# A change to a kernel

A Trainium2 kernel in raw Bass. Each change is traced through the code before it is run; then its result is given, and at the end why.

## The inputs

The reference program's inputs, by name, type and shape:

~~~text
L0_attn_u: float32 [4, 2048, 512]
L0_attn_W_omega: float32 [64, 512]
L0_attn_b_omega: float32 [64]
L0_attn_W_zeta: float32 [64, 512]
L0_attn_b_zeta: float32 [64]
L0_attn_W_B: float32 [128, 512]
L0_attn_b_B: float32 [128]
L0_attn_C: float32 [512, 128]
L0_attn_D_mat: float32 [512, 512]
L0_ffn_W_r: float32 [512, 512]
L0_ffn_W_k: float32 [512, 512]
L0_ffn_W_v: float32 [512, 512]
L0_ffn_mu_r: float32 [512]
L0_ffn_mu_k: float32 [512]
L0_c: float32 [4, 512]
L0_wmod: float32 [512, 3072]
~~~

## The kernel

This version passes the check below. Parts that the changes do not touch are left out, as marked.

~~~python
from contextlib import ExitStack
import numpy as np
import concourse.bass as bass
from concourse import mybir
F32 = mybir.dt.float32
F32R = mybir.dt.float32r
ALU = mybir.AluOpType
ACT = mybir.ActivationFunctionType
B, T, D, M = 4, 2048, 512, 64
P = 128
KC = D // P
CHUNK, UNIT, HALF = 512, 256, 256
CPB = T // CHUNK
UPB = T // UNIT
NCHUNK, NUNIT = B * CPB, B * UPB
TPU, TPC = UNIT // P, CHUNK // P
TOP = 4
DT, OMEGA_MIN, OMEGA_MAX, EPS, GATE_MIN = 0.01, 1e-4, 100.0, 1e-5, 0.25
EXP_CAP = 1e30
A_K, A_R, B_K, B_R, FIRST_K, FIRST_R, SHIFT, NTAB = 0, 4, 8, 12, 16, 20, 24, 28
STEP_ZETA, STEP_OMEGA, STEP_RECIPROCAL = 1, 3, 5
STEP_PREFIX = STEP_RECIPROCAL + 11 + 4 * (TOP - 1) + 5 * ((HALF >> TOP).bit_length() - 1)
STEP_ROOTS = STEP_PREFIX + 6
STEPS = STEP_ROOTS + 2 * (TOP - 1) + 5
EDGES = 2 + 3 * (UPB - 1)
WARM = (20, 8)
def build(nc, d):
    ctx = ExitStack()
    with ctx:
        def sb(name, shape, dt=F32):
            return ctx.enter_context(nc.sbuf_tensor(name, shape, dt))
        def sem(name):
            return ctx.enter_context(nc.semaphore(name))
# ... lines 34 to 78 left out
        with nc.sbuf_tensor("stage_mix", [P, 2, KC, D], F32) as stage_mix:
            pass
        mixs = [[sb(f"mix_{n}_{w}", [P, KC, UNIT], F32R) for w in ("hi", "lo")] for n in "kr"]
        with nc.sbuf_tensor("stage_kk", [P, KC, D], F32) as stage_kk:
            pass
        kks = [sb(f"kk_{m}", [P, KC, UNIT], F32R) for m in ("hi", "lo")]
        with nc.sbuf_tensor("stage_out", [P, KC, D], F32) as stage_out:
# ... lines 86 to 104 left out
        STAGE = {"sa": x2_a, "ca": x2_b, "proj": kk[:, :, :].rearrange("p a (c t) -> p (a c) t", c=2),
                 "wd": stage_out, "wc": xs, "ga": x2_a, "gb": mix_place, "cb": stage_mix[:, 1], "sb": mix_place,
                 "wk": stage_mix[:, 0], "wr": x2_b, "wv": stage_kk}
        def banks(name):
            return ctx.enter_context(nc.psum_tensor(name, [P, 2, 512], F32))
        ps_kr, ps_tv, ps_pt, ps_cd = banks("ps_kr"), banks("ps_tv"), banks("ps_pt"), banks("ps_cd")
        s_c = sem("s_c")
        s_const = sem("s_const")
# ... lines 113 to 143 left out
        s_h_hi, s_h_lo = sem("s_h_hi"), sem("s_h_lo")
        s_p = sem("s_p")
        s_pev = sem("s_pev")
        s_wexp = sem("s_wexp")
# ... lines 148 to 179 left out
        def mod_piece(v):
            return d["wmod"][:, v * D:(v + 1) * D].rearrange("(k p) n -> p k n", p=P)
        def weight_piece(name):
            return d[name].rearrange("(k p) n -> p k n", p=P)
        f0_rows = f0[0:B, :, :, :].rearrange("p q i t -> p q (i t)")
        ROW = {"sa": f0_rows[:, 0, :], "ca": f0_rows[:, 1, :], "cb": f0_rows[:, 1, :], "sb": rt[0:B, 0, :]}
        MOD_PART = {"sa": 0, "ca": 1, "ga": 2, "sb": 3, "cb": 4, "gb": 5}
        WEIGHTS = {"proj": proj, "wd": wd, "wc": wc, "wk": wk, "wr": wr, "wv": wv}
        def h_done(q, k):
            return q * KC + k + 1 - (2 if q else 0)
# ... lines 190 to 192 left out
            def x0_half(i):
                sp.dma_start(x_in[:, 2 * i:2 * i + 2, :], x_rows[0][:, 2 * i:2 * i + 2, :]).then_inc(s_x0[i], 16)
            def mod_in(what):
                sp.dma_start(STAGE[what][:, :, :], mod_piece(MOD_PART[what])).then_inc(s_in[what], 16)
            def weight_in(what):
                sp.dma_start(STAGE[what][:, :, :], weight_piece(what)).then_inc(s_in[what], 16)
# ... lines 199 to 262 left out
        def _(pe):
            def product(out, act, weight, acc0=True, acc1=True, last=None, passes=((0, 0), (0, 1), (1, 0))):
                n = len(act[0])
                mm = None
                for a, w in passes:
                    if (a, w) == passes[2] and last is not None:
                        pe.wait_ge(*last)
                    for k in range(n):
                        mm = pe.matmul(out, act[a][k], weight[w][k],
                                       start=acc0 and a == 0 and w == 0 and k == 0,
                                       stop=acc1 and (a, w) == passes[2] and k == n - 1)
                return mm
            def t1_blocks(q, ks):
                for k in ks:
                    for i in range(TPC):
                        mm = pe.transpose(ps_pt[:, k % 2, i * P:(i + 1) * P],
                                          x_in[:, i, k * P:(k + 1) * P], ident[:, :])
                    mm.then_inc(s_t1, 1)
            def projections(q):
                h_q = h[q % 2]
                pe.wait_ge(s_h_hi, q * KC + KC)
                pe.wait_ge(s_h_lo, q * KC + KC)
                for m in range(2):
                    product(ps_pt[:, m, :],
                            [[proj[w][:, k, m * P:(m + 1) * P] for k in range(KC)] for w in range(2)],
                            [[h_q[w][:, k, :] for k in range(KC)] for w in range(2)]).then_inc(s_p, 1)
            def h_part(u, banks, tiles=range(TPU)):
                h_q, at = h[(u // 2) % 2], (u % 2) * UNIT
                for i in tiles:
                    t = slice(at + i * P, at + (i + 1) * P)
                    product(banks[:, i, :], [[h_q[w][:, k, t] for k in range(KC)] for w in range(2)],
                            [[wd[w][:, k, :] for k in range(KC)] for w in range(2)], acc1=False)
            def states_part(u, banks, tiles=range(TPU)):
                for i in tiles:
                    t = slice((u % 2) * UNIT + i * P, (u % 2) * UNIT + (i + 1) * P)
                    product(banks[:, i, :], [[xss[w][:, t]] for w in range(2)],
                            [[wc[w][:, :]] for w in range(2)], acc0=False).then_inc(s_cd, 1)
            def t2_blocks(u):
                pe.wait_ge(s_xn2, u * TPU + TPU)
                for k in range(KC):
                    for i in range(TPU):
                        at = (k % 2) * UNIT + i * P
                        mm = pe.transpose(ps_tv[:, k // 2, at:at + P], xn2[:, i, k * P:(k + 1) * P],
                                          ident[:, :])
                    mm.then_inc(s_t2, 1)
            def keep_busy(bank, count):
                for _ in range(count):
                    pe.matmul(bank, warm[:, 0:P], warm[:, :], start=True, stop=True)
            def row_to_columns(what, bank):
                pe.wait_ge(s_row_of[what], 1)
                for k in range(KC):
                    mm = pe.transpose(bank[:, k * B:(k + 1) * B], ROW[what][:, k * P:(k + 1) * P], ident[0:B, 0:B])
                mm.then_inc(s_cols[what], 1)
            def modulation(what, row):
                pe.wait_ge(s_in[what], 16)
                for k in range(KC):
                    mm = pe.matmul(row, silu_c[:, k, :], STAGE[what][:, k, :], start=(k == 0), stop=(k == KC - 1))
                mm.then_inc(s_mod[what], 1)
            def rest_transposed_in(q):
                for k in (2, 3):
                    pe.wait_ge(s_h, h_done(q, k - 2))
                    t1_blocks(q, (k,))
            def transposed_at_once(q, banks, ks=range(KC)):
                for k in ks:
                    for i in range(TPC):
                        mm = pe.transpose(banks[k // 2][:, k % 2, i * P:(i + 1) * P],
                                          x_in[:, i, k * P:(k + 1) * P], ident[:, :])
                    mm.then_inc(s_t1, 1)
            def first_projections(q):
                pe.wait_ge(s_h_hi, q * KC + KC)
                for m in range(2):
                    product(ps_pt[:, m, :],
                            [[proj[w][:, k, m * P:(m + 1) * P] for k in range(KC)] for w in range(2)],
                            [[h[q][w][:, k, :] for k in range(KC)] for w in range(2)],
                            last=(s_h_lo, q * KC + KC), passes=((0, 0), (1, 0), (0, 1))).then_inc(s_p, 1)
            pe.wait_ge(s_warm, 1)
            keep_busy(ps_cd[:, 0, :], WARM[0])
            pe.wait_ge(s_silu, 2)
            modulation("sa", ps_tv[0:B, 0, :])
# ... lines 342 to 344 left out
            pe.wait_ge(s_xn1, 1)
            pe.wait_ge(s_xn1_rest, 1)
            transposed_at_once(0, (ps_pt, ps_cd), (0, 1))
            row_to_columns("ca", ps_kr[:, 1, :])
            transposed_at_once(0, (ps_pt, ps_cd), (2, 3))
            modulation("gb", ps_tv[0:B, 1, :])
            pe.wait_ge(s_weight_lo["proj"], 1)
            first_projections(0)
            modulation("ga", ps_tv[0:B, 0, :])
            pe.wait_ge(s_tab_h, 2)
            modulation("cb", ps_kr[0:B, 0, :])
            pe.wait_ge(s_weight_lo["wd"], 1)
            h_part(0, ps_cd)
            modulation("sb", ps_kr[0:B, 1, :])
            pe.wait_ge(s_pev, 1)
            pe.wait_ge(s_f0, 1)
            pe.wait_ge(s_xn1, 2)
            pe.wait_ge(s_row, 2)
            transposed_at_once(1, (ps_pt, ps_tv))
            pe.wait_ge(s_row_of["cb"], 1)
            pe.wait_ge(s_row_of["sb"], 1)
            h_part(1, ps_kr)
            pe.wait_ge(s_h, h_done(1, 3))
            row_to_columns("cb", ps_tv[:, 1, :])
            row_to_columns("sb", ps_tv[:, 0, :])
            pe.wait_ge(s_weight_lo["wc"], 1)
            pe.wait_ge(s_xs_first_hi, 1)
            pe.wait_ge(s_xs_first_lo, 1)
            states_part(0, ps_cd)
            first_projections(1)
            pe.wait_ge(s_xs_hi, 1)
            pe.wait_ge(s_xs_lo, 1)
            states_part(1, ps_kr)
            pe.wait_ge(s_tab_m, 2)
            t2_blocks(0)
            pe.wait_ge(s_gated, TPU)
            h_part(2, ps_cd)
            def k_product(u):
                pe.wait_ge(s_mix_hi[0], u * 2 + 2)
                pe.wait_ge(s_mix_lo[0], u * 2 + 2)
                pe.wait_ge(s_rt, u * TPU + TPU)
                if u == 0:
                    pe.wait_ge(s_weight_lo["wk"], 2)
                for m in range(KC):
                    mm = product(ps_kr[:, m // 2, (m % 2) * UNIT:(m % 2 + 1) * UNIT],
                                 [[wk[w][:, k, m * P:(m + 1) * P] for k in range(KC)] for w in range(2)],
                                 [[mixs[0][w][:, k, :] for k in range(KC)] for w in range(2)])
                    if m % 2:
                        mm.then_inc(s_k, 1)
            def r_product(u):
                pe.wait_ge(s_mix_hi[1], u * 2 + 2)
                pe.wait_ge(s_mix_lo[1], u * 2 + 2)
                pe.wait_ge(s_relu, u * 2 + 2)
                if u == 0:
                    pe.wait_ge(s_weight_lo["wr"], 1)
                for i in range(TPU):
                    product(ps_kr[:, i, :],
                            [[mixs[1][w][:, k, i * P:(i + 1) * P] for k in range(KC)] for w in range(2)],
                            [[wr[w][:, k, :] for k in range(KC)] for w in range(2)]).then_inc(s_r, 1)
            def v_product(u):
                pe.wait_ge(s_kk_hi, u * 2 + 2)
                pe.wait_ge(s_kk_lo, u * 2 + 2)
                if u == 0:
                    pe.wait_ge(s_weight_lo["wv"], 1)
                if u + 1 < NUNIT and u != 1:
                    pe.wait_ge(s_mix, u * 2 * KC + 4 * KC)
                else:
                    pe.wait_ge(s_rv, u * TPU + TPU)
                for i in range(TPU):
                    product(ps_tv[:, i, :],
                            [[kks[w][:, k, i * P:(i + 1) * P] for k in range(KC)] for w in range(2)],
                            [[wv[w][:, k, :] for k in range(KC)] for w in range(2)]).then_inc(s_v, 1)
            def cd_product(u):
                pe.wait_ge(s_gated, u * TPU)
                h_part(u, ps_cd)
                pe.wait_ge(s_xs_hi, u // 2 + 1)
                pe.wait_ge(s_xs_lo, u // 2 + 1)
                states_part(u, ps_cd)
            def t1_first_half(q):
                pe.wait_ge(s_xn1, q + 1)
                pe.wait_ge(s_pev, q)
                t1_blocks(q, (0, 1))
            def transposed_mixes_in(u):
                pe.wait_ge(s_rv, u * TPU)
                t2_blocks(u)
            pe.wait_ge(s_gated, 2 * TPU)
            k_product(0)
            transposed_mixes_in(1)
            r_product(0)
            t1_first_half(2)
            v_product(0)
            rest_transposed_in(2)
            k_product(1)
            projections(2)
            r_product(1)
            v_product(1)
            pe.wait_ge(s_xs_hi, 2)
            pe.wait_ge(s_xs_lo, 2)
            states_part(2, ps_cd)
            t1_first_half(3)
            pe.wait_ge(s_gated, 3 * TPU)
            h_part(3, ps_cd)
            pe.wait_ge(s_rv, 3 * TPU)
            t2_blocks(2)
            states_part(3, ps_cd)
            rest_transposed_in(3)
            for u in range(2, NUNIT):
                q = u // 2
                k_product(u)
                if u + 1 < NUNIT:
                    transposed_mixes_in(u + 1)
                if u % 2 == 0:
                    if q + 2 < NCHUNK:
                        projections(q + 2)
                    r_product(u)
                    if u + 2 < NUNIT:
                        cd_product(u + 2)
                else:
                    if u + 2 < NUNIT:
                        cd_product(u + 2)
                    if q + 3 < NCHUNK:
                        t1_first_half(q + 3)
                    r_product(u)
                    if q + 3 < NCHUNK:
                        rest_transposed_in(q + 3)
                v_product(u)
        @block.scalar
        def _(act):
            def sums1(q):
                act.wait_ge(s_xin, q * 16)
                for i in range(TPC):
                    act.activation(x_in[:, i, :], x_in[:, i, :], ACT.Identity, accum_out=sum1[:, i:i + 1])\
                       .then_inc(s_sum1, 1)
                act.wait_ge(s_sum1, q * TPC)
                act.activation(neg_mean1[:, :], sum1[:, :], ACT.Identity, scale=-1.0 / D).then_inc(s_mean1, 1)
            def squares(x, neg_mean, scratch, out, count, s_sq):
                for i in range(out.shape[1]):
                    if count + i >= 2:
                        act.wait_ge(s_sq, count + i - 1)
                    act.activation(scratch[:, i % 2, :], x[:, i, :], ACT.Square, bias=neg_mean[:, i:i + 1],
                                   accum_out=out[:, i:i + 1]).then_inc(s_sq, 1)
            def squares1(q):
                act.wait_ge(s_mean1, q + 1)
                squares(x_in, neg_mean1, square_out1, sq1, q * TPC, s_sq1)
            def statistics2(u):
                act.wait_ge(s_x2, u * TPU + TPU)
                act.activation(neg_mean2[:, u % 2, :], sum2[:, u % 2, :], ACT.Identity, scale=-1.0 / D)\
                   .then_inc(s_mean2, 1)
                act.wait_ge(s_mean2, u + 1)
                squares(x2[:, u % 4], neg_mean2[:, u % 2], square_out2, sq2[:, u % 2], u * TPU, s_sq2)
            def normalise1(q, tiles=range(TPC)):
                act.wait_ge(s_norm_bias1, q + 1)
                for i in tiles:
                    mm = act.activation(x_in[:, i, :], x_in[:, i, :], ACT.Identity, bias=norm_bias1[:, i:i + 1],
                                        scale=rstd1[:, i:i + 1])
                mm.then_inc(s_xn1, 1)
            def h_blocks(q, ks):
                if q % CPB == 0:
                    act.wait_ge(s_cur_h, q // CPB + 1)
                if q:
                    act.wait_ge(s_h_lo, q * KC)
                for k in ks:
                    act.wait_ge(s_t1, q * KC + k + 1)
                    src = ps_tv if q == 1 and k >= 2 else ps_pt
                    act.activation(h_full[:, k, :], src[:, k % 2, :], ACT.Identity,
                                   bias=cur_h[:, KC + k:KC + k + 1], scale=cur_h[:, k:k + 1]).then_inc(s_h, 1)
            def h_high(q, ks):
                if q >= 2:
                    act.wait_ge(s_cd, q * TPC - TPC)
                for k in ks:
                    if q == 0 and k >= 2:
                        act.wait_ge(s_h_rest, k - 1)
                    else:
                        act.wait_ge(s_h, h_done(q, k))
                    act.activation(h[q % 2][0][:, k, :], h_full[:, k, :], ACT.Identity).then_inc(s_h_hi, 1)
            def angles_first():
                lower, upper = slice(0, M), slice(M, 2 * M)
                halves = [(slice(n * M, n * M + M), slice(n * HALF, (n + 1) * HALF)) for n in range(2)]
                act.wait_ge(s_p, 1)
                for to, cols in halves:
                    mm = act.activation(om_exp[to, :], ps_pt[lower, 0, cols], ACT.Abs, bias=scan_bias[lower, 0:1])
                mm.then_inc(s_abs, 1)
                for to, cols in halves:
                    act.activation(ze[to, :], ps_pt[upper, 0, cols], ACT.Exp, bias=scan_bias[upper, 1:2])
                act.wait_ge(s_abs, 1)
                act.activation(om_exp[:, :], om_exp[:, :], ACT.Exp, scale=-1.0).then_inc(s_wexp, 1)
                for to, cols in halves:
                    mm = act.activation(om_pos[to, :], ps_pt[lower, 0, cols], ACT.Relu, bias=scan_bias[lower, 0:1])
                mm.then_inc(s_pev, 1)
                act.wait_ge(s_wexp, 1)
                act.activation(om_exp[:, :], om_exp[:, :], ACT.Ln, bias=1.0).then_inc(s_softln, 1)
            lower, upper = slice(0, M), slice(M, 2 * M)
            halves = [(slice(n * M, n * M + M), slice(n * HALF, (n + 1) * HALF)) for n in range(2)]
            def omega_out(q):
                act.wait_ge(s_rec, (q - 1) * STEPS + STEP_RECIPROCAL)
                act.wait_ge(s_p, q * 2 + 1)
                for to, cols in halves:
                    act.activation(om_pos[to, :], ps_pt[lower, 0, cols], ACT.Relu, bias=scan_bias[lower, 0:1])
                    act.activation(om_exp[to, :], ps_pt[lower, 0, cols], ACT.Abs, bias=scan_bias[lower, 0:1])
            def zeta_and_b_out(q):
                for to, cols in halves:
                    act.activation(ze[to, :], ps_pt[upper, 0, cols], ACT.Exp, bias=scan_bias[upper, 1:2])
                act.wait_ge(s_p, q * 2 + 2)
                if q == 1:
                    act.wait_ge(s_cols["cb"], 1)
                for to, cols in halves:
                    act.activation(f0[to, q % 2, 0, :], ps_pt[lower, 1, cols], ACT.Identity,
                                   bias=scan_bias[lower, 2:3])
                    mm = act.activation(f0[to, q % 2, 1, :], ps_pt[upper, 1, cols], ACT.Identity,
                                        bias=y_bias[upper, :], scale=1.0 / DT)
                mm.then_inc(s_pev, 1)
            def projections_out(q):
                omega_out(q)
                zeta_and_b_out(q)
            def softplus_parts(q):
                act.wait_ge(s_pev, q + 1)
                act.activation(om_exp[:, :], om_exp[:, :], ACT.Exp, scale=-1.0).then_inc(s_wexp, 1)
                act.wait_ge(s_wexp, q + 1)
                act.activation(om_exp[:, :], om_exp[:, :], ACT.Ln, bias=1.0).then_inc(s_softln, 1)
            def squared_angle(q):
                act.wait_ge(s_rec, q * STEPS + STEP_OMEGA)
                act.activation(hh[:, :], om_pos[:, :], ACT.Square, scale=DT).then_inc(s_hh, 1)
            def states_out_first():
                for half in range(2):
                    frm, cols = slice(half * M, half * M + M), slice(half * HALF, (half + 1) * HALF)
                    if half == 0:
                        act.wait_ge(s_rec, STEPS)
                        act.wait_ge(s_weight_lo["wc"], 1)
                    act.activation(xs[0:M, cols], state[frm, 0, 1:HALF + 1], ACT.Identity)
                    act.activation(xs[M:2 * M, cols], state[frm, 1, 1:HALF + 1], ACT.Identity, scale=DT)\
                       .then_inc((s_xs_first, s_xs)[half], 1)
                    act.wait_ge((s_xs_first, s_xs)[half], 1)
                    act.activation(xss[0][:, cols], xs[:, cols], ACT.Identity)\
                       .then_inc((s_xs_first_hi, s_xs_hi)[half], 1)
            def states_out(q):
                act.wait_ge(s_rec, q * STEPS + STEPS)
                if q:
                    act.wait_ge(s_xs_lo, q)
                for half in range(2):
                    frm, cols = slice(half * M, half * M + M), slice(half * HALF, (half + 1) * HALF)
                    act.activation(xs[0:M, cols], state[frm, 0, 1:HALF + 1], ACT.Identity)
                    mm = act.activation(xs[M:2 * M, cols], state[frm, 1, 1:HALF + 1], ACT.Identity, scale=DT)
                mm.then_inc(s_xs, 1)
                if q:
                    act.wait_ge(s_cd, q * TPC)
                act.wait_ge(s_xs, q + 1)
                act.activation(xss[0][:, :], xs[:, :], ACT.Identity).then_inc(s_xs_hi, 1)
            def shifted(u):
                if u % UPB == 0:
                    act.wait_ge(s_cur_m, u // UPB + 1)
                if u == 0:
                    act.wait_ge(s_mod["sb"], 1)
                else:
                    act.wait_ge(s_mix_lo[0], u * 2)
                    act.wait_ge(s_mix_lo[1], u * 2)
                for j in range(2):
                    act.wait_ge(s_t2, u * KC + 2 * j + 2)
                    for n, beta in ((0, B_K), (1, B_R)):
                        for c in range(2):
                            k = 2 * j + c
                            mm = act.activation(mix[n][:, k, 1:UNIT], ps_tv[:, j, c * UNIT:(c + 1) * UNIT - 1],
                                                ACT.Identity, bias=cur_m[:, SHIFT + k:SHIFT + k + 1],
                                                scale=cur_m[:, beta + k:beta + k + 1])
                    mm.then_inc(s_prev, 1)
            def mix_high(u, n):
                if u:
                    act.wait_ge((s_k, s_r)[n], u * 2)
                elif n == 0:
                    act.wait_ge(s_weight_lo["wk"], 2)
                for j in range(2):
                    act.wait_ge(s_mix, u * 2 * KC + KC * j + 2 * n + 2)
                    act.activation(mixs[n][0][:, 2 * j:2 * j + 2, :], mix[n][:, 2 * j:2 * j + 2, :], ACT.Identity)\
                       .then_inc(s_mix_hi[n], 1)
            def relu(u):
                if u:
                    act.wait_ge(s_kk_lo, u * 2)
                for i in range(2):
                    act.wait_ge(s_k, u * 2 + i + 1)
                    act.activation(kk[:, i, :], ps_kr[:, i, :], ACT.Relu).then_inc(s_relu, 1)
            def relu_squared(u):
                for i in range(2):
                    act.wait_ge(s_relu, u * 2 + i + 1)
                    act.activation(kk[:, i, :], kk[:, i, :], ACT.Square).then_inc(s_kk, 1)
                if u:
                    act.wait_ge(s_v, u * TPU)
                else:
                    act.wait_ge(s_weight_lo["wv"], 1)
                for i in range(2):
                    act.wait_ge(s_kk, u * 2 + i + 1)
                    act.activation(kks[0][:, 2 * i:2 * i + 2, :], kk[:, i, :].rearrange("p (c t) -> p c t", c=2),
                                   ACT.Identity).then_inc(s_kk_hi, 1)
            def tanh(u):
                act.wait_ge(s_out, u * TPU + TPU)
                for i in range(TPU):
                    act.wait_ge(s_r, u * TPU + i + 1)
                    act.activation(rt[:, i, :], ps_kr[:, i, :], ACT.Tanh, scale=0.5).then_inc(s_rt, 1)
            def weight_high(what):
                act.wait_ge(s_in[what], 48 if what == "proj" else 16)
                hi = WEIGHTS[what][0]
                src = STAGE[what]
                if what == "wc":
                    act.activation(hi[:, :], src[:, :], ACT.Identity).then_inc(s_weight_hi[what], 1)
                else:
                    act.activation(hi[:, :, :], src[:, :, :], ACT.Identity).then_inc(s_weight_hi[what], 1)
            def mod_row_out(what, row):
                act.wait_ge(s_mod[what], 1)
                if what == "cb":
                    act.wait_ge(s_cols["ca"], 1)
                if what == "sb":
                    act.wait_ge(s_weight_lo["wd"], 1)
                act.activation(ROW[what], row, ACT.Identity).then_inc(s_row_of[what], 1)
            def row_out(what, row, place):
                act.wait_ge(s_mod[what], 1)
                act.wait_ge(s_weight_lo["proj"], 1)
                act.activation(place, row, ACT.Identity).then_inc(s_row, 1)
            act.sem_inc(s_rt, TPU)
            act.wait_ge(s_c, 16)
            act.activation(silu_c[:, :, :], c_in[:, :, :], ACT.Exp, scale=-1.0).then_inc(s_silu, 1)
            act.wait_ge(s_const, 48)
            act.activation(y_bias[:, :], scan_bias[:, 3:4], ACT.Identity, scale=1.0 / DT).then_inc(s_y_bias, 1)
            mod_row_out("sa", ps_tv[0:B, 0, :])
            normalise1(0, (0, 1))
            weight_high("proj")
            mod_row_out("ca", ps_tv[0:B, 1, :])
            h_blocks(0, (0, 1))
            h_high(0, range(KC))
            weight_high("wd")
            row_out("gb", ps_tv[0:B, 1, :], kk[0:B, 1, :])
            weight_high("wc")
            angles_first()
            squared_angle(0)
            row_out("ga", ps_tv[0:B, 0, :], kk[0:B, 0, :])
            sums1(1)
            mod_row_out("cb", ps_kr[0:B, 0, :])
            squares1(1)
            weight_high("wk")
            normalise1(1)
            weight_high("wr")
            mod_row_out("sb", ps_kr[0:B, 1, :])
            h_blocks(1, range(KC))
            h_high(1, range(KC))
            states_out_first()
            weight_high("wv")
            statistics2(0)
            omega_out(1)
            shifted(0)
            mix_high(0, 0)
            statistics2(1)
            mix_high(0, 1)
            zeta_and_b_out(1)
            softplus_parts(1)
            relu(0)
            squared_angle(1)
            sums1(2)
            squares1(2)
            shifted(1)
            relu_squared(0)
            normalise1(2)
            h_blocks(2, (0, 1))
            mix_high(1, 0)
            tanh(0)
            h_high(2, (0, 1))
            h_blocks(2, (2, 3))
            h_high(2, (2, 3))
            mix_high(1, 1)
            relu(1)
            relu_squared(1)
            projections_out(2)
            softplus_parts(2)
            states_out(1)
            tanh(1)
            squared_angle(2)
            normalise1(3)
            h_blocks(3, (0, 1))
            statistics2(2)
            h_high(3, (0, 1))
            shifted(2)
            mix_high(2, 0)
            mix_high(2, 1)
            h_blocks(3, (2, 3))
            h_high(3, (2, 3))
            statistics2(3)
            for u in range(2, NUNIT):
                q = u // 2
                next_mix, next_cd, next_t1 = u + 1 < NUNIT, u + 2 < NUNIT, q + 3 < NCHUNK
                relu(u)
                if next_mix:
                    shifted(u + 1)
                if u % 2 == 0:
                    relu_squared(u)
                    if next_mix:
                        mix_high(u + 1, 0)
                    if next_cd:
                        states_out(q + 1)
                    tanh(u)
                    if next_mix:
                        mix_high(u + 1, 1)
                    if q + 2 < NCHUNK:
                        projections_out(q + 2)
                        softplus_parts(q + 2)
                        squared_angle(q + 2)
                    if next_cd:
                        statistics2(u + 2)
                    if next_t1:
                        normalise1(q + 3)
                else:
                    relu_squared(u)
                    if next_mix:
                        mix_high(u + 1, 0)
                    if next_t1:
                        h_blocks(q + 3, (0, 1))
                        h_high(q + 3, (0, 1))
                    if next_cd:
                        statistics2(u + 2)
                    if next_mix:
                        mix_high(u + 1, 1)
                    tanh(u)
                    if next_t1:
                        h_blocks(q + 3, (2, 3))
                        h_high(q + 3, (2, 3))
        @block.vector
        def _(dve):
            def low(out, full, high, s_low):
                dve.tensor_tensor(out, full, high.bitcast(F32), ALU.subtract).then_inc(s_low, 1)
            def h_low(q, ks):
                for k in ks:
                    dve.wait_ge(s_h_hi, q * KC + k + 1)
                    low(h[q % 2][1][:, k, :], h_full[:, k, :], h[q % 2][0][:, k, :], s_h_lo)
                    yield
            def states_low(q):
                dve.wait_ge(s_xs_hi, q + 1)
                low(xss[1][:, :], xs[:, :], xss[0][:, :], s_xs_lo)
                yield
            def mix_low(u, n):
                for j in range(2):
                    k = slice(2 * j, 2 * j + 2)
                    dve.wait_ge(s_mix_hi[n], u * 2 + j + 1)
                    low(mixs[n][1][:, k, :], mix[n][:, k, :], mixs[n][0][:, k, :], s_mix_lo[n])
                    yield
            def k_low(u):
                for i in range(2):
                    dve.wait_ge(s_kk_hi, u * 2 + i + 1)
                    k = slice(2 * i, 2 * i + 2)
                    low(kks[1][:, k, :], kk[:, i, :].rearrange("p (c t) -> p c t", c=2), kks[0][:, k, :], s_kk_lo)
                    yield
            def new_columns(b, table, cur, s_cur):
                dve.tensor_copy(cur[:, :], table[:, b, :]).then_inc(s_cur, 1)
            def mixes(u):
                b, s = u // UPB, u % UPB
                at = b * EDGES + (0 if s == 0 else 2 + 3 * (s - 1))
                n_edges = 2 if s == 0 else 3
                if s == 0:
                    dve.wait_ge(s_cur_m, b + 1)
                if u:
                    for n in range(2):
                        dve.wait_ge(s_mix_hi[n], u * 2)
                        dve.wait_ge(s_mix_lo[n], u * 2)
                cols = mix_full[:, :, :, 0]
                def both(at):
                    return cur_m[:, at:at + 2 * KC].rearrange("p (n k) -> p n k", n=2)
                if s == 0:
                    dve.tensor_copy(cols, both(FIRST_K)).then_inc(s_edge, 1)
                else:
                    dve.wait_ge(s_edge, at)
                    dve.tensor_tensor(cols, last_n[:, :].unsqueeze(1).broadcast_to([P, 2, KC]), both(B_K), ALU.mult)\
                       .then_inc(s_edge, 1)
                    yield
                    dve.wait_ge(s_edge, at + 1)
                    dve.tensor_tensor(cols, cols, cur_m[:, SHIFT:SHIFT + KC].unsqueeze(1).broadcast_to([P, 2, KC]),
                                      ALU.add).then_inc(s_edge, 1)
                yield
                dve.wait_ge(s_edge, at + n_edges - 1)
                for j in range(2):
                    dve.wait_ge(s_prev, u * 2 + j + 1)
                    if j == 1:
                        dve.tensor_copy(last_n[:, :],
                                        ps_tv[:, :, :].rearrange("p a (c t) -> p (a c) t", c=2)[:, :, UNIT - 1])\
                           .then_inc(s_edge, 1)
                        yield
                    for n, alpha in ((0, A_K), (1, A_R)):
                        for c in range(2):
                            k = 2 * j + c
                            dve.scalar_tensor_tensor(mix[n][:, k, :], ps_tv[:, j, c * UNIT:(c + 1) * UNIT],
                                                     cur_m[:, alpha + k:alpha + k + 1], mix[n][:, k, :],
                                                     ALU.mult, ALU.add).then_inc(s_mix, 1)
                            yield
            def residual(u, banks=ps_cd, gated=xn2):
                b, r = u // UPB, u % 4
                if u % UPB == 0:
# ... lines 834 to 846 left out
            def normalise2(u):
                dve.wait_ge(s_rstd2, u + 1)
                for i in range(TPU):
                    dve.tensor_scalar(xn2[:, i, :], x2[:, u % 4, i, :], neg_mean2[:, u % 2, i:i + 1],
                                      rstd2[:, u % 2, i:i + 1], ALU.add, ALU.mult).then_inc(s_xn2, 1)
                    yield
# ... lines 853 to 866 left out
            def gated_tanh(u):
                if u % UPB == 0:
                    dve.wait_ge(s_gate_b, u // UPB * 16 + 16)
                for i in range(TPU):
                    dve.wait_ge(s_rt, u * TPU + TPU + i + 1)
                    dve.scalar_tensor_tensor(rt[:, i, :], rt[:, i, :], 1.0, gate_b[:, :], ALU.add, ALU.mult)\
                       .then_inc(s_rvg, 1)
                    yield
            def read_out(u):
                for i in range(TPU):
                    dve.wait_ge(s_v, u * TPU + i + 1)
                    dve.wait_ge(s_rvg, u * TPU + i + 1)
                    dve.tensor_tensor(rt[:, i, :], ps_tv[:, i, :], rt[:, i, :], ALU.mult).then_inc(s_rv, 1)
                    yield
            def add_out(u):
                for i in range(TPU):
                    dve.wait_ge(s_rv, u * TPU + TPU + i + 1)
                    dve.tensor_tensor(x2[:, u % 4, i, :], x2[:, u % 4, i, :], rt[:, i, :], ALU.add).then_inc(s_out, 1)
                    yield
            def tmp(t, *shape):
                n = int(np.prod(shape))
                if len(shape) == 3:
                    return t[:, 0:n].rearrange("p (a b c) -> p a b c", a=shape[0], b=shape[1])
                return t[:, 0:n].rearrange("p (a b) -> p a b", a=shape[0])
            def recurrence(q):
                base, s, f = q * STEPS, q % CPB, f0[:, q % 2]
                def after(n):
                    dve.wait_ge(s_rec, base + n)
# ... lines 895 to 1047 left out
            def run(*steps):
                for g in steps:
                    for _ in g:
                        pass
            def take(steps, count):
                for _ in range(count):
                    next(steps, None)
            def beside(steps, main, per):
                for _ in main:
                    take(steps, per)
            prep = [0]
            def then(ins):
                prep[0] += 1
                ins.then_inc(s_prep, 1)
            def after_prep():
                dve.wait_ge(s_prep, prep[0])
            def columns(what, bank, out, add, s_read):
                dve.wait_ge(s_cols[what], 1)
                src = bank[:, 0:KC * B].rearrange("p (k b) -> p b k", k=KC)
                dve.tensor_scalar(out, src, add, None, ALU.add).then_inc(s_read, 1)
# ... lines 1068 to 1090 left out
                for at, a, col in ((A_R, cb1, mu[:, 0:1, :]), (A_K, cb1, mu[:, 1:2, :]),
                                   (B_R, cb1, one_minus_mu[:, 0:1, :]), (B_K, cb1, one_minus_mu[:, 1:2, :]),
                                   (FIRST_R, None, mu[:, 0:1, :]), (FIRST_K, None, mu[:, 1:2, :])):
                    src = shift if a is None else a[:, :, :]
                    then(dve.tensor_tensor(tab_m[:, :, at:at + KC], src, col.broadcast_to([P, B, KC]), ALU.mult))
                    yield
                after_prep()
                new_columns(0, tab_m, cur_m, s_cur_m)
                yield
            dve.memset(warm[:, :], 1.0).then_inc(s_warm, 1)
            then(dve.memset(state[:, 2, :], 1.0))
            dve.sem_inc(s_rv, TPU)
            dve.sem_inc(s_out, TPU)
            dve.wait_ge(s_silu, 1)
            then(dve.tensor_scalar(silu_c[:, :, :], silu_c[:, :, :], EXP_CAP, 1.0, ALU.min, ALU.add))
            after_prep()
            then(dve.reciprocal(silu_c[:, :, :], silu_c[:, :, :]))
            after_prep()
            dve.tensor_tensor(silu_c[:, :, :], silu_c[:, :, :], c_in[:, :, :], ALU.mult).then_inc(s_silu, 1)
            def half_low(what, half):
                dve.wait_ge(s_weight_hi[what], 1)
                (hi, lo), k = WEIGHTS[what], slice(2 * half, 2 * half + 2)
                low(lo[:, k, :], STAGE[what][:, k, :], hi[:, k, :], s_weight_lo[what])
            def weight_low(what):
                dve.wait_ge(s_weight_hi[what], 1)
                hi, lo = WEIGHTS[what]
                src = STAGE[what]
                if what == "wc":
                    low(lo[:, :], src[:, :], hi[:, :], s_weight_lo[what])
                else:
                    low(lo[:, :, :], src[:, :, :], hi[:, :, :], s_weight_lo[what])
            for i in range(TPC):
                dve.wait_ge(s_x0[i // 2], 16)
                dve.bn_stats(bn_parts[:, i, :], x_in[:, i, :]).then_inc(s_bn, 1)
            for i in range(TPC):
                dve.wait_ge(s_bn, i + 1)
                dve.bn_aggr(bn[:, i, :], bn_parts[:, i, :]).then_inc(s_sq1, 1)
            dve.wait_ge(s_sq1, TPC)
            dve.tensor_scalar(neg_mean1[:, :], bn[:, :, 0], -1.0, None, ALU.mult).then_inc(s_mean1, 1)
            dve.wait_ge(s_mean1, 1)
            dve.wait_ge(s_rstd1, 1)
            for i in (2, 3):
                mm = dve.tensor_scalar(x_in[:, i, :], x_in[:, i, :], neg_mean1[:, i:i + 1], rstd1[:, i:i + 1],
                                       ALU.add, ALU.mult)
            mm.then_inc(s_xn1_rest, 1)
            dve.wait_ge(s_const, 48)
            columns("sa", ps_kr[:, 0, :], tab_h[:, :, KC:2 * KC], 0.0, s_tab_h)
            weight_low("proj")
            columns("ca", ps_kr[:, 1, :], tab_h[:, :, 0:KC], 1.0, s_tab_h)
            dve.wait_ge(s_tab_h, 2)
            new_columns(0, tab_h, cur_h, s_cur_h)
            dve.wait_ge(s_cur_h, 1)
            for k in (2, 3):
                dve.wait_ge(s_t1, k + 1)
                dve.tensor_scalar(h_full[:, k, :], ps_cd[:, k % 2, :], cur_h[:, k:k + 1], cur_h[:, KC + k:KC + k + 1],
                                  ALU.mult, ALU.add).then_inc(s_h_rest, 1)
            run(h_low(0, range(KC)))
            weight_low("wd")
            weight_low("wc")
            dve.wait_ge(s_y_bias, 1)
            dve.wait_ge(s_p, 2)
            for n in range(2):
                to, cols = slice(n * M, n * M + M), slice(n * HALF, (n + 1) * HALF)
                dve.tensor_scalar(f0[to, 0, 0, :], ps_pt[0:M, 1, cols], scan_bias[0:M, 2:3], None, ALU.add)
                mm = dve.tensor_scalar(f0[to, 0, 1, :], ps_pt[M:2 * M, 1, cols], 1.0 / DT, y_bias[M:2 * M, :],
                                       ALU.mult, ALU.add)
            mm.then_inc(s_f0, 1)
            dve.wait_ge(s_f0, 1)
            rec, later = recurrence(0), recurrence(1)
            take(rec, 38)
            beside(rec, gates(), 3)
            run(rec)
            for half, s_hi, s_lo in ((0, s_xs_first_hi, s_xs_first_lo), (1, s_xs_hi, s_xs_lo)):
                run(h_low(1, (2 * half, 2 * half + 1)))
                cols = slice(half * HALF, (half + 1) * HALF)
                dve.wait_ge(s_hi, 1)
                low(xss[1][:, cols], xs[:, cols], xss[0][:, cols], s_lo)
            run(residual(0))
            run(mixer_table())
            half_low("wk", 0)
            run(normalise2(0))
            half_low("wk", 1)
            first_residual = residual(1, ps_kr, rt)
            take(first_residual, 2)
            run(mixes(0))
            run(mix_low(0, 0))
            run(first_residual)
            weight_low("wr")
            run(mix_low(0, 1))
            run(normalise2(1))
            take(later, 16)
            weight_low("wv")
            take(later, 3)
            beside(later, mixes(1), 1)
            run(k_low(0))
            beside(later, gated_tanh(0), 1)
            run(mix_low(1, 0))
            run(h_low(2, (0, 1)))
            run(mix_low(1, 1))
            beside(later, read_out(0), 1)
            run(h_low(2, (2, 3)))
            beside(later, add_out(0), 1)
            beside(later, k_low(1), 2)
            run(later)
            later = recurrence(2)
            run(statistics1(3))
            run(states_low(1))
            run(gated_tanh(1))
            take(later, 3)
            run(residual(2))
            run(read_out(1))
            take(later, 2)
            run(normalise2(2))
            take(later, 8)
            beside(later, add_out(1), 2)
            run(mixes(2))
            run(mix_low(2, 0))
            beside(later, residual(3), 1)
            run(mix_low(2, 1))
            beside(later, h_low(3, (0, 1)), 1)
            run(normalise2(3))
            beside(later, h_low(3, (2, 3)), 1)
            rec = later
            for u in range(2, NUNIT):
                q, b, s = u // 2, u // UPB, u % UPB
                next_mix, next_cd, next_t1 = u + 1 < NUNIT, u + 2 < NUNIT, q + 3 < NCHUNK
                if s + 1 == UPB and next_mix:
                    new_columns(b + 1, tab_m, cur_m, s_cur_m)
                if u % 2 == 0:
                    if u > 2:
                        beside(rec, read_out(u - 1), 2)
                        beside(rec, add_out(u - 1), 2)
                    if next_t1:
                        beside(rec, statistics1(q + 3), 1)
                    if next_mix:
                        beside(rec, mixes(u + 1), 1)
                    beside(rec, k_low(u), 2)
                    run(rec)
                    rec = recurrence(q + 2) if q + 2 < NCHUNK else iter(())
                    if next_mix:
                        run(mix_low(u + 1, 0))
                    if next_cd:
                        run(states_low(q + 1))
                    run(gated_tanh(u))
                    if next_mix:
                        run(mix_low(u + 1, 1))
                    take(rec, 1)
                    if next_cd:
                        run(residual(u + 2))
                    take(rec, 2)
                    out_of_banks = read_out(u)
                    take(out_of_banks, 1)
                    take(rec, 2)
                    run(out_of_banks)
                    if next_cd:
                        beside(rec, normalise2(u + 2), 1)
                    take(rec, 4)
                else:
                    if s // 2 + 3 == CPB and next_t1:
                        new_columns(b + 1, tab_h, cur_h, s_cur_h)
                    beside(rec, add_out(u - 1), 2)
                    if next_mix:
                        beside(rec, mixes(u + 1), 1)
                    if next_cd:
                        beside(rec, residual(u + 2), 1)
                    beside(rec, k_low(u), 1)
                    if next_mix:
                        run(mix_low(u + 1, 0))
                    if next_t1:
                        beside(rec, h_low(q + 3, (0, 1)), 1)
                    if next_mix:
                        run(mix_low(u + 1, 1))
                    if next_cd:
                        beside(rec, normalise2(u + 2), 1)
                    beside(rec, gated_tanh(u), 1)
                    if next_t1:
                        beside(rec, h_low(q + 3, (2, 3)), 1)
            run(read_out(NUNIT - 1))
            run(add_out(NUNIT - 1))
        @block.gpsimd
        def _(pool):
            def rstd_of(sq, var, rstd, index, s_sq, s_var, s_rstd):
                n = sq.shape[1]
                pool.wait_ge(s_sq, index * n + n)
                pool.tensor_scalar(var[:, :], sq[:, :], 1.0 / D, EPS, ALU.mult, ALU.add).then_inc(s_var, 1)
                pool.wait_ge(s_var, index + 1)
                pool.tensor_tensor(rstd[:, :], var[:, :], minus_half[:, 0:n], ALU.pow).then_inc(s_rstd, 1)
            def rstd1_of(q):
                if 1 <= q <= 2:
                    rstd_of(sq1, var1, rstd1, q, s_sq1, s_var1, s_rstd1)
                else:
                    pool.wait_ge(s_sq1, q * TPC + TPC)
                    pool.tensor_scalar(var1[:, :], bn[:, :, 1], 1.0, EPS, ALU.mult, ALU.add).then_inc(s_var1, 1)
                    pool.wait_ge(s_var1, q + 1)
                    pool.tensor_tensor(rstd1[:, :], var1[:, :], minus_half[:, :], ALU.pow).then_inc(s_rstd1, 1)
                pool.wait_ge(s_rstd1, q + 1)
                pool.wait_ge(s_mean1, q + 1)
                pool.tensor_tensor(norm_bias1[:, :], neg_mean1[:, :], rstd1[:, :], ALU.mult).then_inc(s_norm_bias1, 1)
            def rstd2_of(u):
                rstd_of(sq2[:, u % 2], var2[:, u % 2], rstd2[:, u % 2], u, s_sq2, s_var2, s_rstd2)
# ... lines 1291 to 1306 left out
def kernel(**inputs):
    import concourse.bacc as bacc
    from concourse.bass_utils import run_bass_kernel_spmd
    def a(name):
        return np.asarray(inputs["L0_" + name])
    def t(w):
        return np.ascontiguousarray(w.T)
    b_b = a("attn_b_B")
    arrays = {
# ... lines 1316 to 1318 left out
        "scan_bias": np.ascontiguousarray(np.stack(
            [np.tile(v, 2) for v in (a("attn_b_omega"), a("attn_b_zeta"), b_b[:M], b_b[M:])], axis=1)),
# ... lines 1321 to 1329 left out
    dram = {k: nc.dram_tensor(f"in_{k}", v.shape, F32, kind="ExternalInput").ap() for k, v in arrays.items()}
    dram["gate_rows"] = nc.dram_tensor("gate_rows", [2, B, D], F32, kind="Internal").ap()
    dram["out"] = nc.dram_tensor("out", [B * T, D], F32, kind="ExternalOutput").ap()
# ... lines 1333 to 1336 left out
~~~

## The check

Each version is built for the chip and then run in the instruction-level simulator with its race detector on. The run must end, and the outputs must be finite and agree with the reference within bounds. A version can fail by a data race, a semaphore race, a deadlock, NaN or inf, wrong values, a read of memory that it has not written, or a refusal by the build. The simulator fills memory that was never written with NaN and refuses most reads of bytes that still belong to an earlier tile. The race detector takes semaphore waits and drains, with what follows from them, as order. Queue order serves between TensorE's matmuls and transposes, except in the row-tile case below; on another engine it does not order a compute instruction's write after an earlier compute instruction's read, whatever the distance. It also counts as data races, when nothing orders them, two engines on one PSUM bank and 32-partition quadrant, reads included; two matmuls from different row tiles of one tiling mode into one bank and quadrant; and two Pool instructions in which different Q7 cores both read or both write the same 16 partitions, the cores being counted from each operand's start partition. A wait on an engine's compute instruction covers its earlier compute instructions. Most reads of SBUF or PSUM bytes last written under another tensor's name are refused, padding included.

## Change 1, to the kernel above

~~~diff
--- before.py
+++ after.py
@@ -431,21 +431,22 @@
             k_product(0)
             transposed_mixes_in(1)
             r_product(0)
+            v_product(0)
             t1_first_half(2)
-            v_product(0)
+            k_product(1)
             rest_transposed_in(2)
-            k_product(1)
+            r_product(1)
             projections(2)
-            r_product(1)
             v_product(1)
             pe.wait_ge(s_xs_hi, 2)
             pe.wait_ge(s_xs_lo, 2)
             states_part(2, ps_cd)
             t1_first_half(3)
             pe.wait_ge(s_gated, 3 * TPU)
-            h_part(3, ps_cd)
+            h_part(3, ps_cd, (0,))
             pe.wait_ge(s_rv, 3 * TPU)
             t2_blocks(2)
+            h_part(3, ps_cd, (1,))
             states_part(3, ps_cd)
             rest_transposed_in(3)
             for u in range(2, NUNIT):
@@ -541,9 +542,11 @@
                 for to, cols in halves:
                     act.activation(om_pos[to, :], ps_pt[lower, 0, cols], ACT.Relu, bias=scan_bias[lower, 0:1])
                     act.activation(om_exp[to, :], ps_pt[lower, 0, cols], ACT.Abs, bias=scan_bias[lower, 0:1])
-            def zeta_and_b_out(q):
+            def zeta_out(q):
+                act.wait_ge(s_p, q * 2 + 1)
                 for to, cols in halves:
                     act.activation(ze[to, :], ps_pt[upper, 0, cols], ACT.Exp, bias=scan_bias[upper, 1:2])
+            def b_out(q):
                 act.wait_ge(s_p, q * 2 + 2)
                 if q == 1:
                     act.wait_ge(s_cols["cb"], 1)
@@ -555,7 +558,8 @@
                 mm.then_inc(s_pev, 1)
             def projections_out(q):
                 omega_out(q)
-                zeta_and_b_out(q)
+                zeta_out(q)
+                b_out(q)
             def softplus_parts(q):
                 act.wait_ge(s_pev, q + 1)
                 act.activation(om_exp[:, :], om_exp[:, :], ACT.Exp, scale=-1.0).then_inc(s_wexp, 1)
@@ -687,22 +691,23 @@
             weight_high("wv")
             statistics2(0)
             omega_out(1)
+            zeta_out(1)
             shifted(0)
             mix_high(0, 0)
+            b_out(1)
+            mix_high(0, 1)
             statistics2(1)
-            mix_high(0, 1)
-            zeta_and_b_out(1)
             softplus_parts(1)
             relu(0)
             squared_angle(1)
+            relu_squared(0)
+            shifted(1)
             sums1(2)
+            mix_high(1, 0)
             squares1(2)
-            shifted(1)
-            relu_squared(0)
+            tanh(0)
             normalise1(2)
             h_blocks(2, (0, 1))
-            mix_high(1, 0)
-            tanh(0)
             h_high(2, (0, 1))
             h_blocks(2, (2, 3))
             h_high(2, (2, 3))
@@ -713,13 +718,13 @@
             softplus_parts(2)
             states_out(1)
             tanh(1)
+            normalise1(3)
             squared_angle(2)
-            normalise1(3)
+            statistics2(2)
             h_blocks(3, (0, 1))
-            statistics2(2)
-            h_high(3, (0, 1))
             shifted(2)
             mix_high(2, 0)
+            h_high(3, (0, 1))
             mix_high(2, 1)
             h_blocks(3, (2, 3))
             h_high(3, (2, 3))
@@ -1177,14 +1182,15 @@
             run(first_residual)
             weight_low("wr")
             run(mix_low(0, 1))
+            take(later, 3)
             run(normalise2(1))
-            take(later, 16)
+            take(later, 4)
+            run(k_low(0))
             weight_low("wv")
-            take(later, 3)
+            take(later, 9)
             beside(later, mixes(1), 1)
-            run(k_low(0))
+            run(mix_low(1, 0))
             beside(later, gated_tanh(0), 1)
-            run(mix_low(1, 0))
             run(h_low(2, (0, 1)))
             run(mix_low(1, 1))
             beside(later, read_out(0), 1)
~~~

### Trace

1. The hunks in the diff's order.
   - PE, start-up: `v_product(0)` moves before `t1_first_half(2)`, `k_product(1)` before `rest_transposed_in(2)`, and `r_product(1)` before `projections(2)`. Banks touched: ps_kr, ps_tv, ps_pt.
   - PE: `h_part(3, ps_cd)` is split into tile 0, then `t2_blocks(2)`, then tile 1. Banks: ps_cd, ps_tv.
   - ACT: `zeta_and_b_out` becomes `zeta_out` (with a new wait on s_p at q*2+1) and `b_out`. `projections_out` calls both.
   - ACT, start-up: `zeta_out(1)` and `b_out(1)` move earlier. `statistics2(1)` goes after `mix_high(0, 1)`. `relu_squared(0)`, `shifted(1)`, `mix_high(1, 0)` and `tanh(0)` move earlier around `sums1(2)`, `squares1(2)` and `normalise1(2)`.
   - ACT: `normalise1(3)`, `statistics2(2)` and `h_high(3, (0, 1))` are reordered.
   - DVE: `take(later, 16)`, `weight_low("wv")`, `take(later, 3)` become take 3, `normalise2(1)`, take 4, `k_low(0)`, `weight_low("wv")`, take 9. `mix_low(1, 0)` moves before `gated_tanh(0)`.

2. PE order around unit 0. Does the earlier `v_product(0)` overwrite ps_tv before it has been read? It waits `s_mix` at 0 + 4*4 = 16. Each unit's `mixes` increments 2*2*2 = 8 times, so 16 means mixes(1) is complete. In `mixes`, `last_n` is copied from ps_tv before the j = 1 operations of the same queue, so the wait on the later instructions covers that copy. ACT's `shifted(1)` reads precede through s_prev at 4, which mixes(1) waits for. The bank is free at that point.

3. `k_product(1)` before `rest_transposed_in(2)`: it waits s_mix_hi[0] and s_mix_lo[0] at 4, and s_rt at 4. s_rt starts with 2 from `act.sem_inc(s_rt, TPU)`, and `tanh(0)` adds 2. On ACT, `tanh(0)` now stands before `h_blocks(2, (0, 1))`, and `mix_high(1, 0)` stands before it too. On DVE, `mix_low(1, 0)` stands before `gated_tanh(0)`. No h block is needed first, so this wait closes no cycle by itself.

4. `zeta_out(1)`: could it overwrite `ze` while recurrence(0) still reads it? `states_out_first()` stands earlier on ACT and waits `s_rec` at STEPS, the whole first recurrence. The new wait s_p at 3 repeats the one in `omega_out(1)`. ps_pt bank 0 is complete at s_p = 3, and `first_projections(1)` then writes bank 1 only. This read is ordered.

5. `b_out(1)`: it writes f0[:, 1] after s_p at 4 and `s_cols["cb"]` at 1. Row cb in f0_rows[:, 1] has been transposed by then. On PE, `first_projections(1)` stands before `states_part(1)` and `t2_blocks(0)`, so s_p = 4 does not depend on anything later on ACT. It precedes `t1_first_half(2)`, whose `pe.wait_ge(s_pev, 2)` it feeds. That closes.

6. `statistics2(1)` after `mix_high(0, 1)`: it waits s_x2 at 4, from residual(1). DVE finishes `run(first_residual)` before `mix_low(0, 1)`. `mix_high(0, 1)` waits s_mix up to 8, from `mixes(0)`, which comes earlier still. No cycle arises. `normalise2(1)` then waits s_rstd2 at 2, which follows from `squares`.

7. DVE's early takes of recurrence(1): its body is left out (lines 895 to 1047), so the exact waits are not traced. ACT can supply its inputs: `b_out(1)` gives s_pev, and `softplus_parts(1)` gives s_softln after `statistics2(1)`, which needs only the residual already run. `squared_angle(1)` waits s_rec at STEPS + 3, and DVE has taken 7 steps by the end of the second take. The printed lines show no stop here.

8. Does ACT reach `relu_squared(0)`? `relu(0)` waits s_k at 1 and 2. `k_product(0)` needs s_mix_hi[0] and s_mix_lo[0] at 2, s_rt at 2, `s_weight_lo["wk"]` at 2 and s_gated at 4. DVE gives its share in `half_low("wk", ...)`, `mix_low(0, 0)` and residuals 0 and 1, all before this region. So ACT enters `relu_squared(0)` and squares kk for i = 0 and 1, with s_kk reaching 2.

9. Next in `relu_squared(0)`, u = 0 takes the branch `act.wait_ge(s_weight_lo["wv"], 1)`. Only after it come the two activations into `kks[0]` that end in `.then_inc(s_kk_hi, 1)`. Who raises `s_weight_lo["wv"]`? It is `low(lo[:, :, :], src[:, :, :], hi[:, :, :], s_weight_lo[what])` in `weight_low("wv")` on DVE. `weight_high("wv")` on ACT raises only `s_weight_hi` and has already run.

10. Where does DVE stand? Its new order is `take(later, 4)`, `run(k_low(0))`, `weight_low("wv")`. `k_low(0)` with i = 0 issues `dve.wait_ge(s_kk_hi, u * 2 + i + 1)`, that is s_kk_hi at 1. The printed code increments s_kk_hi only in `relu_squared`, and its value is 0 because u = 0 is the first trip. DVE therefore stops before `weight_low("wv")`.

11. Could either side get past? ACT's queue holds both kks[0] activations behind the wait on `s_weight_lo["wv"]`. DVE's queue holds the only `weight_low("wv")` behind the wait on s_kk_hi. The Trainium skill says that each engine has its own instruction stream and synchronises with the others through semaphores, so a wait at the head of either stream cannot be skipped. In the old order `weight_low("wv")` stood before `k_low(0)`, with the `take(later, 16)` ahead of it depending on nothing behind the kk split, and the loop was open. Now ACT waits for DVE and DVE for ACT, on every schedule.

12. Effect on PE: `r_product(0)` waits s_relu at 2 and the mix halves, and can finish. `v_product(0)` waits s_kk_hi at 2 and never starts. ACT's `shifted(1)` and DVE's `mixes(1)` are not reached.

13. The remaining places, briefly. The split of `h_part(3)` keeps tile 1 before `states_part(3)`, and the `acc1=False` groups lie in separate banks `banks[:, i, :]`, so interleaving `t2_blocks(2)` in ps_tv leaves them alone. `normalise1(3)` before `squared_angle(2)` touches x_in and hh separately. All of these lie after the stop.

14. Weighing: no race or uninitialised read was found before the stop. The cycle between `s_weight_lo["wv"]` and `s_kk_hi` is certain, and it is met at unit 0. The forecast is that the run never ends: ACT, DVE and PE stand on their waits.

Verdict before the run: it deadlocks (chance of passing: 2 in 100).

### Result

The version deadlocked.

~~~text
DeadlockException: Deadlock detected!
simulate(): machine quiescent with 19 timeline(s) still parked — deadlock:
  core 0 I-12465: parked on SemWait { wait: SyncWait { sync_type: semaphore, id: 167, ant_name: Some("s_sq1"), wait_mode: sem_ge_imm, wait_value: Some(12), wait_reg: None }, receive_overhead_ns: 35 }
  core 0 I-5985: parked on SemWait { wait: SyncWait { sync_type: semaphore, id: 125, ant_name: Some("s_wv_lo"), wait_mode: sem_ge_imm, wait_value: Some(1), wait_reg: None }, receive_overhead_ns: 4 }
  core 0 I-622: parked on SemWait { wait: SyncWait { sync_type: semaphore, id: 211, ant_name: Some("s_kk_hi"), wait_mode: sem_ge_imm, wait_value: Some(2), wait_reg: None }, receive_overhead_ns: 12 }
  core 0 I-8549: parked on SemWait { wait: SyncWait { sync_type: semaphore, id: 211, ant_name: Some("s_kk_hi"), wait_mode: sem_ge_imm, wait_value: Some(1), wait_reg: None }, receive_overhead_ns: 7 }
[cut]
~~~

## Trying a fix

Steps 9 to 11 found this fault. The message's `s_wv_lo` at 1 is ACT in `relu_squared(0)`; `s_kk_hi` at 1 is DVE in `k_low(0)`, and at 2 PE in `v_product(0)`. `weight_low("wv")` must precede `k_low(0)`. The list is cut after `s_kk_hi` at 1.

~~~diff
--- before.py
+++ after.py
@@ -1186,6 +1186,6 @@
             run(normalise2(1))
             take(later, 4)
+            weight_low("wv")
             run(k_low(0))
-            weight_low("wv")
             take(later, 9)
             beside(later, mixes(1), 1)
~~~

`weight_low("wv")` waits only for `weight_high("wv")`, which ACT has already run, so `s_kk_hi` can rise and `k_low(0)` passes. The write of `kks[1]` stays ordered after the staging read through `s_weight_lo["wv"]` and `s_kk_hi`. From there `shifted(1)`, `mixes(1)`, `v_product(0)`, `tanh(0)` and `k_product(1)` follow without a printed cycle. The risk is a second fault behind the stop, in the left-out recurrence or Pool order; it weighs less than the repair. Chance of passing: 84 in 100.

The patched version passed the check.

The run confirms that one swap on DVE frees the start-up; the patched version was not run on a chip. The patch cures the fault and adds no wait. It gives up one part of the change, `k_low(0)` ahead of `weight_low("wv")`, while `k_low(0)` stays ahead of the nine takes and of `mixes(1)`. No second fault showed, and the printed lines show no other place to mend.

## Why change 1 failed

A semaphore's raiser must not stand behind a wait that can be met only after that semaphore has risen. The rule follows from the order of the waits and from the Trainium skill's big-picture page: engines run their own streams and meet through semaphores. Before the change, `weight_low("wv")` stood ahead of `k_low(0)`. The skill's hang page lists unsatisfiable waits as a cause, so a chip would hang too (not run).

The trace in hindsight. The forecast of the trace was right, and steps 9 to 11 decided it. The counts hold: s_mix 4*4 = 16, and 3 + 4 = 7 takes before the stop. Step 7 rested on the left-out recurrence body. The patched version, which differs from the failing one in one order on DVE, settles that doubt for the simulator, and likewise the reorderings of steps 2 to 6 and 13, which the failing run did not all reach.

To carry over. When an instruction that raises a semaphore, such as the one for a weight's low part, is moved past a wait on one engine's queue, check whether the awaited semaphore can rise only after the moved instruction, directly or through other engines. A wait in a `u == 0` branch is easy to miss.
